# A change to a kernel

A Trainium2 kernel in raw Bass. Each change is traced through the code before it is run; then its result is given, and at the end why.

## The inputs

From the reference program:

~~~python
kernel_name = 'mk_flamingo_gated_d4_seqx_r4_73cd3e'
~~~

The reference program's inputs, by name, type and shape:

~~~text
x: float32 [16, 128, 256]
ctx_1024: float32 [16, 128, 256]
mask_BxSxS2_ik1: int32 [16, 128, 128]
g_xattn: float32 [4]
g_ffn: float32 [4]
L0_ffn_norm1_w: float32 [256]
L0_ffn_Wq: float32 [256, 256]
L0_ffn_Wk: float32 [256, 64]
L0_ffn_Wv: float32 [256, 64]
L0_ffn_Wo: float32 [256, 256]
L0_ffn_norm2_w: float32 [256]
L0_ffn_router_w: float32 [256, 8]
L0_ffn_router_b: float32 [8]
L0_ffn_W1: float32 [8, 256, 1024]
L0_ffn_b1: float32 [8, 1024]
L0_ffn_W2: float32 [8, 256, 1024]
L0_ffn_b2: float32 [8, 1024]
L0_ffn_W3: float32 [8, 1024, 256]
L0_ffn_b3: float32 [8, 256]
L1_xattn_Wq: float32 [256, 256]
L1_xattn_bq: float32 [256]
L1_xattn_Wk: float32 [256, 256]
L1_xattn_bk: float32 [256]
L1_xattn_Wv: float32 [256, 256]
L1_xattn_bv: float32 [256]
L1_xattn_Wo: float32 [256, 256]
L1_xattn_bo: float32 [256]
L1_ffn_sg_w: float32 [512, 256]
L1_ffn_su_w: float32 [512, 256]
L1_ffn_sd_w: float32 [256, 512]
L1_ffn_router_w: float32 [8, 256]
L1_ffn_routing_bias: float32 [8]
L1_ffn_wg: float32 [8, 512, 256]
L1_ffn_wu: float32 [8, 512, 256]
L1_ffn_wd: float32 [8, 256, 512]
L2_xattn_w_sim: float32 [768]
L2_xattn_b_sim: float32 [1]
L2_xattn_W_qv: float32 [1024, 256]
L2_xattn_b_qv: float32 [256]
L2_ffn_clip_x: float32 [1]
L2_ffn_clip_down: float32 [1]
L2_ffn_w_gate: float32 [704, 256]
L2_ffn_w_up: float32 [704, 256]
L2_ffn_w_down: float32 [256, 704]
L3_xattn_gamma: float32 [256]
L3_xattn_beta: float32 [256]
L3_ffn_Wg: float32 [4, 256]
L3_ffn_bg: float32 [4]
L3_ffn_Wi: float32 [1024, 256]
L3_ffn_Wo: float32 [256, 1024]
L3_ffn_A: float32 [4, 4, 256]
L3_ffn_B: float32 [4, 1024, 4]
~~~

## The kernel

This version passes the check below. Parts that the changes do not touch are left out, as marked.

~~~python
from contextlib import ExitStack
import numpy as np
import concourse.bass as bass
from concourse import mybir
ALU = mybir.AluOpType
ACT = mybir.ActivationFunctionType
AX = mybir.AxisListType.X
F32 = mybir.dt.float32
BF16 = mybir.dt.bfloat16
F32R = mybir.dt.float32r
I32 = mybir.dt.int32
U32 = mybir.dt.uint32
B, S, D = 16, 128, 256
P = 128
KD = D // P
T = B * S
NH, DH = 16, 16
NG = 4
LN_EPS = 1e-5
RMS_EPS = 1e-6
DECAY = 0.9
NEG_CAUSAL = -1e9
NEG_MASK = -9e15
BANK = 512
NB = 8
ROUND = 12582912.0
SLOTS = 256
WIDE, NARROW = 15, 9
ROUTED = WIDE + NARROW
CHUNKS = 2 * WIDE + NARROW
assert CHUNKS == (2 * T + 8 * (P - 1)) // P
TILE_KINDS = "BBSBBSBS" * 3
C_IDENT, C_DECAY, C_COS, C_SIN, C_CAUSAL, C_LESS, C_HEAD, C_IOTA, C_ROW, C_END = (
    0, 128, 256, 384, 512, 640, 768, 776, 792, 800)
def shape_constants():
    c = np.zeros((P, C_END), np.float32)
    t = np.arange(P)
    c[:, C_IDENT:C_IDENT + P] = np.eye(P)
    lag = t[None, :] - t[:, None]
    c[:, C_DECAY:C_DECAY + P] = np.where(lag >= 0, DECAY ** np.maximum(lag, 0).astype(np.float64), 0.0)
    half = D // 2
    power = 10000.0 ** (np.arange(half, dtype=np.float32) / np.float32(half)).astype(np.float64)
    theta = np.float32(1.0) / power.astype(np.float32)
    ang = t[:, None].astype(np.float32) * theta[None, :].astype(np.float32)
    c[:, C_COS:C_COS + half] = np.cos(ang.astype(np.float64))
# ... lines 46 to 52 stand in the diff
class Chain:
    def __init__(self, eng, sem):
        self.eng, self.sem, self.n = eng, sem, 0
    def step(self, ins):
        ins.then_inc(self.sem, 1)
        self.n += 1
    def wait(self):
        self.eng.wait_ge(self.sem, self.n)
def build(nc, I, out):
    top = ExitStack()
    names = {}
    layer_sems = []
    def sb_in(ctx, name, shape, dt=F32):
        return ctx.enter_context(nc.sbuf_tensor(name, shape, dt))
    def sem(name):
        names[name] = names.get(name, 0) + 1
        assert names[name] == 1, name
        handle = nc.alloc_semaphore(name=name)
        layer_sems.append(handle)
        return handle
    def end_layer():
        nc.clear_and_free_semaphores(list(layer_sems))
        nc.all_engine_barrier()
        layer_sems.clear()
    with top:
        X = sb_in(top, "X", [P, B, D])
        Z = sb_in(top, "Z", [P, B, D])
        CONST = sb_in(top, "CONST", [P, C_END])
        IDB = sb_in(top, "IDB", [P, P], BF16)
        GATES = sb_in(top, "GATES", [P, 8])
        STATS = sb_in(top, "STATS", [P, B, 6])
        MV = sb_in(top, "MV", [P, B, 2])
        RSTD = sb_in(top, "RSTD", [P, B])
        SMALL = sb_in(top, "SMALL", [P, 4, B])
        PS = top.enter_context(nc.psum_tensor("PS", [P, NB, BANK], F32))
        TOKENS = nc.dram_tensor("rows_by_token", (T, D), F32, kind="Internal").ap()
        YT = nc.dram_tensor("results_by_choice", (2 * T + CHUNKS * P, D), F32, kind="Internal").ap()
        ZT = None
        def new_zt(ctx):
            nonlocal ZT
            names["ZT"] = names.get("ZT", 0) + 1
            ZT = sb_in(ctx, f"ZT{names['ZT']}", [P, KD, T])
        IDENT = CONST[:, C_IDENT:C_IDENT + P]
        RND = sb_in(top, "RND", [P, 1])
        s_const = sem("const_loaded")
        s_ctx, s_ctxT = (nc.alloc_semaphore(name=n) for n in ("ctx_loaded", "ctxT_loaded"))
        context = ExitStack()
        CTX = sb_in(context, "CTX", [P, B, D])
        CTXT = sb_in(context, "CTXT", [P, KD, T])
        def stats(b, src):
            return nc.vector.bn_stats(STATS[:, b, :], src[:, b, :])
        def load():
            PARTS = 4
            s_x = [sem(f"x_loaded{n}") for n in range(PARTS)]
            s_xs, s_gate = sem("x_stats"), sem("gates_done")
            part = lambda n: slice(n * B // PARTS, (n + 1) * B // PARTS)
            with nc.Block() as block:
# ... lines 110 to 143 left out
        def layernorm(tag, rms=False, src=None, have_stats=False, turned=False, loads=()):
# ... lines 145 to 150 left out
            with nc.Block() as block:
# ... lines 152 to 216 left out
                def _(act):
# ... lines 218 to 220 left out
                    def normalise(h):
                        act.wait_ge(s_ok, h + 1)
                        for b in range(h * HB + 1, (h + 1) * HB, 2):
                            nc.scalar.activation(Z[:, b, :], src[:, b, :], ACT.Identity, bias=SMALL[:, 2, b:b + 1],
                                                 scale=RSTD[:, b:b + 1]).then_inc(s_za, 1)
# ... lines 226 to 329 left out
                        on_pool(pool)
        def cols_job(src, at, dst, c, n, bias=None):
            def empty(bank):
                target = dst[:, c, n * BANK:(n + 1) * BANK]
                if bias is None:
                    return nc.scalar.copy(target, bank)
                return nc.scalar.activation(target, bank, ACT.Identity, bias=bias[:, c:c + 1])
            return (src, at + c * P, P, None, "act", empty)
        def values_job(src, at, V, heads, n, r, bias=None):
            def empty(bank):
                target = V[:, n * (BANK // S) + r, :, 0:DH]
                rows = bank[:, 0:heads * DH].rearrange("p (h e) -> p h e", e=DH)
                if bias is None:
                    return nc.vector.tensor_copy(target, rows)
                return nc.vector.tensor_tensor(target, rows, bias.rearrange("p (h e) -> p h e", e=DH), ALU.add)
            return (src, at, heads * DH, r, "dve", empty)
        def decay_layer():
            with ExitStack() as c:
                SQ = sb_in(c, "l0x_SQ", [P, B, D])
                R = sb_in(c, "l0x_R", [P, B, D])
                s_sq, s_r, s_t, s_x, s_st = (sem(f"l0x_{n}") for n in ("sq", "r", "t", "x", "stats"))
                with nc.Block() as block:
                    @block.scalar
                    def _(act):
                        act.wait_ge(s_ctx, 16)
                        for j in range(B // 2):
                            nc.scalar.activation(SQ[:, 2 * j:2 * j + 2, :], CTX[:, 2 * j:2 * j + 2, :],
                                                 ACT.Square).then_inc(s_sq, 1)
                    @block.tensor
                    def _(pe):
                        for j in range(B // 2):
                            pe.wait_ge(s_sq, j + 1)
                            nc.tensor.matmul(PS[:, j, :], CONST[:, C_DECAY:C_DECAY + P], SQ[:, 2 * j:2 * j + 2, :],
                                             start=True, stop=True).then_inc(s_r, 1)
                    @block.vector
                    def _(dve):
                        def x_stats(j):
                            dve.wait_ge(s_x, j + 1)
                            for b in (2 * j, 2 * j + 1):
                                stats(b, X).then_inc(s_st, 1)
                        for j in range(B // 2):
                            two = slice(2 * j, 2 * j + 2)
                            dve.wait_ge(s_r, j + 1)
                            nc.vector.scalar_tensor_tensor(out=R[:, two, :],
                                                           in0=PS[:, j, :].rearrange("p (b d) -> p b d", b=2),
                                                           scalar=GATES[:, 0:1], in1=Z[:, two, :],
                                                           op0=ALU.mult, op1=ALU.mult).then_inc(s_t, 1)
                            if j >= 2:
                                x_stats(j - 2)
                        x_stats(B // 2 - 2)
                        x_stats(B // 2 - 1)
                    @block.gpsimd
                    def _(pool):
                        for j in range(B // 2):
                            two = slice(2 * j, 2 * j + 2)
                            pool.wait_ge(s_t, j + 1)
                            nc.gpsimd.tensor_tensor(X[:, two, :], X[:, two, :], R[:, two, :], ALU.add).then_inc(s_x, 1)
# ... lines 387 to 392 stand in the diff
                NM = sb_in(c, f"{tag}_NM", [P, ER, 8])
                RD = sb_in(c, f"{tag}_RD", [P, 2, NH])
                CM = sb_in(c, f"{tag}_CM", [P, 4, P], BF16)
                OS = sb_in(c, f"{tag}_OS", [P, BANK])
                names_ = ("cm", "kbd", "s", "max", "shifted", "exp", "turned", "pt", "pv", "rd", "ao", "clear", "os", "rows")
                (s_cm, s_kbd, s_s, s_max, s_shift, s_exp, s_turn, s_pt, s_pv, s_rd, s_ao, s_clear, s_os, s_row) = (
                    sem(f"{tag}_{n}") for n in names_)
                bank = lambda h, half: PS[:, 2 * (h % 2) + half, :]
                both = lambda h: PS[:, 2 * (h % 2):2 * (h % 2) + 2, :].rearrange("p u (g s) -> p (u g) s", s=P)
                TP = PS[:, 4:6, :].rearrange("p u n -> p (u n)")
                OT = PS[:, 6, :]
                O = PS[:, 7, :].rearrange("p (h e) -> p h e", e=32)
                STEPS = 2 * B
                with nc.Block() as block:
                    @block.gpsimd
                    def _(pool):
                        for h in range(STEPS):
                            b, chunk = h // 2, h % 2
                            if h >= KR:
                                pool.wait_ge(s_s, h - KR + 1)
                            nc.gpsimd.tensor_tensor(
                                KBD[:, h % KR, :, :],
                                KT[:, chunk, b * S:(b + 1) * S].rearrange("p (o s) -> p o s", o=1)
                                .broadcast_to([P, 4, S]),
                                CONST[:, C_HEAD:C_HEAD + 4].rearrange("p (h o) -> p h o", o=1)
                                .broadcast_to([P, 4, S]),
                                ALU.mult).then_inc(s_kbd, 1)
                    @block.tensor
                    def _(pe):
                        if causal:
                            pe.wait_ge(s_cm, 1)
                        def scores(h):
                            b, chunk = h // 2, h % 2
# ... lines 426 to 431 stand in the diff
                            for half in range(2):
                                rows = slice(64 * half, 64 * half + 64)
                                ins = nc.tensor.matmul(bank(h, half), QT[rows, chunk, b * S:(b + 1) * S],
# ... lines 435 to 441 stand in the diff
                                ins = nc.tensor.transpose(TP[:, n * P:(n + 1) * P],
                                                          E[:, h % ER, n * P:(n + 1) * P], IDENT)
                            ins.then_inc(s_turn, 1)
                        def values(h):
                            b, chunk = h // 2, h % 2
                            pe.wait_ge(s_pt, h + 1)
                            if h == 0:
                                pe.wait_ge(s_clear, 1)
                            if chunk == 0 and b >= 1:
                                pe.wait_ge(s_os, b)
                            for n in range(8):
                                head, slot, at = 8 * chunk + n, 2 * chunk + n // 4, 32 * (n % 4)
                                ins = nc.tensor.matmul(OT[at:at + DH + 1, slot * P:(slot + 1) * P],
                                                       V[:, b, head * groups // NH, :],
                                                       PT[:, h % PR, n * P:(n + 1) * P],
                                                       start=True, stop=True, skip_group_check=True)
                            ins.then_inc(s_pv, 1)
                        def turn_rows(b):
                            pe.wait_ge(s_os, b + 1)
                            if b >= 1:
                                pe.wait_ge(s_ao, b)
                            for slot in range(4):
                                ins = nc.tensor.transpose(PS[:, 7, slot * P:(slot + 1) * P],
                                                          OS[:, slot * P:(slot + 1) * P], IDENT)
                            ins.then_inc(s_row, 1)
                        for h in range(STEPS + 5):
                            if h < STEPS:
                                scores(h)
                            if h >= 6 and h % 2 == 0:
                                turn_rows((h - 6) // 2)
                            if 3 <= h < STEPS + 3:
                                turn(h - 3)
                            if 4 <= h < STEPS + 4:
                                values(h - 4)
                    @block.vector
                    def _(dve):
                        nc.vector.memset(OT, 0.0).then_inc(s_clear, 1)
                        if causal:
                            nc.vector.tensor_copy(
                                CM[:, :, :], CONST[:, C_CAUSAL:C_CAUSAL + P].rearrange("p (o s) -> p o s", o=1)
                                .broadcast_to([P, 4, P])).then_inc(s_cm, 1)
                        def largest(h):
                            dve.wait_ge(s_s, h + 1)
                            nc.vector.tensor_reduce(NM[:, h % ER, :], both(h), AX, ALU.max, negate=True).then_inc(s_max, 1)
                        def shift(h):
                            dve.wait_ge(s_max, h + 1)
# ... lines 488 to 495 stand in the diff
                            nc.vector.reciprocal(RD[:, b % 2, :], O[:, :, DH]).then_inc(s_rd, 1)
                        def norm(b):
                            dve.wait_ge(s_rd, b + 1)
                            nc.vector.tensor_tensor(
                                AO[:, b, :].rearrange("p (h e) -> p h e", e=DH), O[:, :, 0:DH],
                                RD[:, b % 2, :].rearrange("p (h o) -> p h o", o=1).broadcast_to([P, NH, DH]),
                                ALU.mult).then_inc(s_ao, 1)
                        for h in range(STEPS):
                            largest(h)
                            if h % 2 == 0 and h >= 6:
                                sums((h - 6) // 2)
                            shift(h)
                            if h % 2 == 0 and h >= 6:
                                norm((h - 6) // 2)
                        for b in range((STEPS - 8) // 2 + 1, B):
                            sums(b)
                            norm(b)
                    @block.scalar
                    def _(act):
                        def copy(h):
                            act.wait_ge(s_turn, h + 1)
                            if h >= PR:
                                act.wait_ge(s_pv, h - PR + 1)
                            nc.scalar.copy(PT[:, h % PR, :], TP).then_inc(s_pt, 1)
                        def columns(b):
                            act.wait_ge(s_pv, 2 * b + 2)
                            if b >= 1:
                                act.wait_ge(s_row, b)
                            nc.scalar.copy(OS[:, :], OT).then_inc(s_os, 1)
                        for h in range(STEPS + 4):
                            if 2 <= h < STEPS + 2:
                                copy(h - 2)
                            if h >= 4 and h % 2 == 0:
# ... lines 529 to 536 stand in the diff
                AO = sb_in(c, "l0a_AO", [P, B, D])
                with ExitStack() as c2:
                    V = sb_in(c2, "l0a_V", [P, B, NG, DH + 1])
                    QT = sb_in(c2, "l0a_QT", [P, KD, T])
                    KT = sb_in(c2, "l0a_KT", [P, KD, T])
                    with ExitStack() as c3:
                        W = sb_in(c3, "l0a_W", [P, KD, 2 * D + NG * DH])
                        XR = AO
                        with ExitStack() as c4:
                            ZS = sb_in(c4, "l0a_ZS", [P, B, 2, P])
                            TMP = sb_in(c4, "l0a_TMP", [P, 2, B, P])
                            N1 = sb_in(c4, "l0a_N1", [P, D])
                            CS = sb_in(c4, "l0a_CS", [P, 4, P])
                            RF = sb_in(c4, "l0a_RF", [P, 2, B])
                            s_w, s_n, s_st, s_var, s_sd, s_ok, s_cs, s_zs, s_za, s_p, s_xr, s_tr, s_td, s_ta = (
                                sem(f"l0a_{n}") for n in ("w", "norm_w", "steps", "var", "sd", "factors", "tables", "zs_dve",
                                                          "zs_act", "prod", "xr", "xr_turned", "zt_dve", "zt_act"))
                            with nc.Block() as block:
                                @block.sync
                                def _(sp):
                                    sp.dma_start(N1[:, :], I["norm1_rows"]).then_inc(s_n, 16)
                                    at = 0
                                    for w, n in (("L0_ffn_Wq", D), ("wk_rep", D), ("L0_ffn_Wv", NG * DH)):
                                        sp.dma_start(W[:, :, at:at + n],
                                                     I[w].rearrange("(k p) n -> p k n", p=P)).then_inc(s_w, 16)
                                        at += n
                                    sp.wait_ge(s_w, 48)
                                    sp.wait_ge(s_ctxT, 16)
                                HB = B // 2
                                half = lambda h: slice(h * HB, (h + 1) * HB)
                                apart = lambda b: X[:, b, :].rearrange("p (i two) -> p two i", two=2)
                                parity = lambda h, par: ZS[:, half(h), par, :]
                                table = lambda n: (CS[:, n, :].rearrange("p (o i) -> p o i", o=1)
                                                   .broadcast_to([P, HB, P]))
                                @block.vector
                                def _(dve):
                                    ch = Chain(dve, s_st)
                                    for b in range(B):
                                        ch.step(nc.vector.bn_aggr(MV[:, b, :], STATS[:, b, :]))
                                    ch.wait()
                                    nc.vector.tensor_scalar(SMALL[:, 0, :], MV[:, :, 1], LN_EPS, None, ALU.add).then_inc(s_var, 1)
                                    dve.wait_ge(s_n, 16)
                                    we = N1[:, :].rearrange("p (i two) -> p two i", two=2)
                                    for n, (tab, par) in enumerate(((C_COS, 0), (C_SIN, 1), (C_SIN, 0), (C_COS, 1))):
                                        nc.vector.tensor_tensor(CS[:, n, :], CONST[:, tab:tab + P], we[:, par, :],
                                                                ALU.mult).then_inc(s_cs, 1)
                                    dve.wait_ge(s_sd, 1)
                                    ch.step(nc.vector.reciprocal(RSTD[:, :], SMALL[:, 1, :]))
                                    ch.wait()
                                    ch.step(nc.vector.tensor_tensor(SMALL[:, 0, :], MV[:, :, 1], RSTD[:, :], ALU.mult))
                                    ch.wait()
                                    ch.step(nc.vector.tensor_tensor(SMALL[:, 0, :], SMALL[:, 0, :], RSTD[:, :], ALU.mult))
                                    ch.wait()
                                    nc.vector.tensor_scalar(SMALL[:, 0, :], SMALL[:, 0, :], RMS_EPS, None,
                                                            ALU.add).then_inc(s_var, 1)
                                    ch.step(nc.vector.scalar_tensor_tensor(out=SMALL[:, 2, :], in0=MV[:, :, 0], scalar=-1.0,
                                                                           in1=RSTD[:, :], op0=ALU.mult, op1=ALU.mult))
# ... lines 594 to 623 left out
                                def _(act):
# ... lines 625 to 628 left out
                                    for b in range(1, B, 2):
                                        nc.scalar.activation(ZS[:, b, :, :], apart(b), ACT.Identity, bias=RF[:, 1, b:b + 1],
                                                             scale=RF[:, 0, b:b + 1]).then_inc(s_za, 1)
# ... lines 632 to 645 left out
                        project("l0a_qkv", W[:, :, :], [ZT], lambda n: (
                            [cols_job(0, 0, QT, k, n) for k in range(KD)]
                            + [cols_job(0, D, KT, k, n) for k in range(KD)]
                            + [values_job(0, 2 * D, V, NG, n, r) for r in range(BANK // S)]), ones=V[:, :, :, DH],
# ... lines 650 to 697 left out
        def l1_tiles():
            for name, shape in (("V", [P, B, NH, DH + 1]), ("BC", [P, 2, KD]), ("WKV", [P, KD, 2 * D])):
# ... lines 700 to 713 left out
        class KeysValues:
# ... lines 715 to 737 left out
            def act(self, act, lo, hi):
                for u in range(lo, hi):
# ... lines 740 to 745 left out
                    else:
                        ins = nc.scalar.copy(l1["V"][:, n, :, 0:DH],
                                             self.bank(u)[:, 0:D].rearrange("p (h e) -> p h e", e=DH))
# ... lines 749 to 751 left out
        def l1_queries(QT, WO, BO):
            GR, GB = 4, 4
            with ExitStack() as c:
# ... lines 755 to 764 left out
                with nc.Block() as block:
# ... lines 766 to 815 left out
                    def _(act):
# ... lines 817 to 820 left out
                        def normalise(g):
                            act.wait_ge(s_ok, g + 1)
                            for b in range(GB * g, GB * (g + 1)):
                                nc.scalar.activation(Z[:, b, :], X[:, b, :], ACT.Identity, bias=SMALL[:, 2, b:b + 1],
                                                     scale=RSTD[:, b:b + 1]).then_inc(s_z, 1)
# ... lines 826 to 923 left out
        def top_two(s_chain_name, c, dve, SRC, M8, IX, IXF, OH, experts):
# ... lines 925 to 932 left out
            iota = CONST[:, C_IOTA:C_IOTA + experts].rearrange("p (o e) -> p o e", o=1).broadcast_to([P, B, experts])
            for k in range(2):
                c.step(nc.vector.tensor_tensor(
                    OH[:, k, :, :], iota,
                    IXF[:, :, k:k + 1].broadcast_to([P, B, experts]), ALU.is_equal))
            c.wait()
        def route(tag, RW, bias_rows, gating, gate, W12, ROWS, TAB, TE, weights, fill=None):
            E8 = 8
            with ExitStack() as c:
# ... lines 942 to 985 left out
                with nc.Block() as block:
# ... lines 987 to 1018 left out
                    def _(pool):
# ... lines 1020 to 1028 left out
                        for q in range(4):
                            pool.wait_ge(s_oa, q + 1)
                            nc.gpsimd.tensor_tensor(
                                OV[:, quarter(q), 1, :], OA[:, quarter(q), :],
                                CODE[:, quarter(q)].rearrange("p (n o) -> p n o", o=1).broadcast_to([P, QN, CH]),
                                ALU.mult).then_inc(s_oc, 1)
                    @block.scalar
                    def _(act):
# ... lines 1037 to 1039 left out
                        if gating == "softmax":
                            nc.scalar.activation(G[:, 0, :], G[:, 0, :], ACT.Exp).then_inc(s_a, 1)
                        else:
                            nc.scalar.activation(L[:, :, :], L[:, :, :], ACT.Exp, scale=-1.0).then_inc(s_a, 1)
# ... lines 1044 to 1052 left out
                    def _(dve):
                        c = Chain(dve, s_dve)
                        dve.wait_ge(s_log, 1)
                        ins = nc.vector.tensor_tensor(
                            L[:, :, :], logits,
                            bias_rows.rearrange("p (o e) -> p o e", o=1).broadcast_to([P, B, E8]), ALU.add)
# ... lines 1059 to 1118 left out
                        expert_row = lambda t, n: t.rearrange("p (o e) -> p o e", o=1).broadcast_to([P, n, t.shape[1]])
                        tile_col = lambda t, n: t.rearrange("p (t o) -> p t o", o=1).broadcast_to([P, t.shape[1], n])
# ... lines 1121 to 1137 left out
                        over_e = lambda t: t.rearrange("p (o e) -> p o e", o=1).broadcast_to([P, B, E8])
# ... lines 1139 to 1179 left out
                        row = lambda t, n: t.rearrange("p (o n) -> p o n", o=1).broadcast_to([P, QN, n])
                        col = lambda t, n: t.rearrange("p (n o) -> p n o", o=1).broadcast_to([P, QN, n])
# ... lines 1182 to 1186 left out
                        if weights.bias:
                            c.step(nc.vector.tensor_tensor(
                                weights.PICK[:, :, :],
                                CONST[:, C_ROW:C_ROW + 8].rearrange("p (o f) -> p o f", o=1).broadcast_to([P, NARROW, 8]),
# ... lines 1191 to 1244 left out
        def expert_tiles(tag, weights, TAB, fill=None, place=None):
# ... lines 1246 to 1248 left out
            RING = 4
# ... lines 1250 to 1270 left out
            with ExitStack() as c:
                UH = sb_in(c, f"{tag}_UH", [P, RING, KD, 2, P], F32R)
                UL = sb_in(c, f"{tag}_UL", [P, RING, KD, 2, P], F32R)
                DH = sb_in(c, f"{tag}_DH", [P, RING, D], F32R)
                DL = sb_in(c, f"{tag}_DL", [P, RING, D], F32R)
# ... lines 1276 to 1291 left out
                (s_uh, s_ul, s_dh, s_dl, s_turn, s_ch, s_cl, s_up_done, s_silu, s_hr, s_ht, s_hh, s_hl, s_y,
# ... lines 1293 to 1302 left out
                with nc.Block(no_gpsimd_drain=True) as block:
# ... lines 1304 to 1327 left out
                    def _(pe):
                        def turn(t):
# ... lines 1330 to 1336 left out
                            ins.then_inc(s_turn, 1)
                        def up(t, f):
# ... lines 1339 to 1357 left out
                            else:
# ... lines 1359 to 1364 left out
                                if bias:
                                    s = small_index(t)
                                    ins = nc.tensor.matmul(half, PICK[:, s, f:f + 1].broadcast_to([P, P]), BROW[:, :],
# ... lines 1368 to 1374 left out
                        def down(t, f):
# ... lines 1376 to 1382 left out
                            for r in range(R(t)):
                                for p, (h, w) in enumerate(((HH, DH), (HH, DL), (HL, DH))):
# ... lines 1385 to 1405 left out
                    def _(act):
# ... lines 1407 to 1415 left out
                        def down_high(n):
                            t, f = divmod(n, NF)
                            if 0 <= t < tiles:
# ... lines 1419 to 1422 left out
                                nc.scalar.copy(DH[:, f % RING, :], DN[:, t % 2, f, :]).then_inc(s_dh, 1)
# ... lines 1424 to 1446 left out
                        def cols_high(t):
                            act.wait_ge(s_turn, t + 1)
# ... lines 1449 to 1474 left out
                    def _(dve):
# ... lines 1476 to 1515 left out
                        def out_rows(t):
# ... lines 1517 to 1520 left out
                            nc.vector.tensor_tensor(
                                Y[:, t % 2, 0:R(t), :], yb(t),
                                BD[:, t % 2, :].rearrange("p (o d) -> p o d", o=1).broadcast_to([P, R(t), D]),
# ... lines 1524 to 1541 left out
                    def _(pool):
                        def gather(t):
                            if t >= 2:
                                pool.wait_ge(s_turn, t - 1)
# ... lines 1546 to 1562 left out
                        for t in range(tiles):
                            for f in range(NF):
                                pool.wait_ge(s_dh, count(t, f) + 1)
                                nc.gpsimd.tensor_tensor(DL[:, f % RING, :], DN[:, t % 2, f, :],
                                                        DH[:, f % RING, :].bitcast(F32), ALU.subtract).then_inc(s_dl, 1)
# ... lines 1568 to 1574 left out
        class Combine:
            RING = 8
# ... lines 1577 to 1605 left out
        def l0_moe():
# ... lines 1607 to 1612 left out
            with ExitStack() as c1:
# ... lines 1614 to 1616 left out
                with ExitStack() as c2:
# ... lines 1618 to 1626 left out
                    with nc.Block() as block:
# ... lines 1628 to 1641 left out
                        def _(pool):
                            nc.gpsimd.memset(l1["V"][:, :, :, DH], 1.0).then_inc(s_one, 1)
# ... lines 1644 to 1699 left out
        class SharedExpert:
            def __init__(self, c, tag, FF, gate):
                self.FF, self.gate = FF, gate
                self.UH, self.UL = (sb_in(c, f"{tag}_U{n}", [P, KD, 2, FF], F32R) for n in "HL")
                self.DH, self.DL = (sb_in(c, f"{tag}_D{n}", [P, FF // P, D], F32R) for n in "HL")
            def run(self, tag, lo, hi, split=None, on_sp=None, combine=None):
                UH, UL, DH, DL = self.UH, self.UL, self.DH, self.DL
# ... lines 1707 to 1709 left out
                with ExitStack() as c:
# ... lines 1711 to 1724 left out
                    with nc.Block() as block:
# ... lines 1726 to 1730 left out
                        def _(pe):
                            def down(n):
                                for r in range(R):
# ... lines 1734 to 1742 left out
                                    passes = [(h, w, f) for f in range(NF) for h, w in ((HH, DH), (HH, DL), (HL, DH))]
# ... lines 1744 to 1766 left out
                        def _(act):
# ... lines 1768 to 1778 left out
                            if split:
                                for k in range(KD):
                                    nc.scalar.copy(UH[:, k, :, :], split[0][:, k, :, :]).then_inc(s_wh, 1)
                                nc.scalar.copy(DH[:, :, :], split[1][:, :, :]).then_inc(s_wh, 1)
# ... lines 1783 to 1793 left out
                        def _(dve):
# ... lines 1795 to 1810 left out
                            if split:
# ... lines 1812 to 1816 left out
                                nc.vector.tensor_tensor(DL[:, :, :], split[1][:, :, :], DH[:, :, :].bitcast(F32),
# ... lines 1818 to 1846 left out
        def rows_softmax(tag, QT, extra_col, E, NMAX, mask=None, scale=1.0):
            with ExitStack() as c:
                RS = sb_in(c, f"{tag}_RS", [P, 2, B])
                LG = sb_in(c, f"{tag}_LG", [P, 4, S]) if mask else None
                s_s, s_max, s_exp, s_u, s_rec, s_e, s_m = (
                    sem(f"{tag}_{n}") for n in ("scores", "max", "exp", "extra", "recip", "softmax", "masked"))
                W = S + (1 if extra_col else 0)
                with nc.Block() as block:
                    @block.tensor
                    def _(pe):
                        for b in range(B):
                            if b >= 4:
                                pe.wait_ge(s_exp, b - 3)
# ... lines 1860 to 1869 left out
                    def _(dve):
                        for b in range(B):
# ... lines 1872 to 1875 left out
                            if mask:
                                if b >= 4:
                                    dve.wait_ge(s_exp, b - 3)
                                nc.vector.scalar_tensor_tensor(out=LG[:, b % 4, :], in0=logits, scalar=scale,
# ... lines 1880 to 1885 left out
                            nc.vector.tensor_reduce(NMAX[:, b:b + 1], logits, AX, ALU.max,
                                                    negate=True).then_inc(s_max, 1)
                        dve.wait_ge(s_exp, B)
                        nc.vector.reciprocal(RS[:, 1, :], RS[:, 0, :]).then_inc(s_rec, 1)
                        dve.wait_ge(s_rec, 1)
                        nc.vector.tensor_tensor(
                            E[:, :, :], E[:, :, :],
                            RS[:, 1, :].rearrange("p (b o) -> p b o", o=1).broadcast_to([P, B, S]),
                            ALU.mult).then_inc(s_e, 1)
                    @block.scalar
                    def _(act):
                        for b in range(B):
                            act.wait_ge(s_max, b + 1)
                            src = LG[:, b % 4, :] if mask else PS[:, b % 4, 0:S]
                            nc.scalar.activation(E[:, b, :], src, ACT.Exp, bias=NMAX[:, b:b + 1],
                                                 accum_out=RS[:, 0, b:b + 1]).then_inc(s_exp, 1)
        def turn_squares(tag, E, ET):
            s_tr, s_ev = sem(f"{tag}_turned"), sem(f"{tag}_copied")
            with nc.Block() as block:
                @block.tensor
                def _(pe):
                    for b in range(B):
                        ins = nc.tensor.transpose(PS[:, b // 4, (b % 4) * S:(b % 4 + 1) * S], E[:, b, :], IDENT)
# ... lines 1909 to 1948 left out
        def l2_attention():
# ... lines 1950 to 1953 left out
            with ExitStack() as c:
# ... lines 1955 to 1959 left out
                E = sb_in(c, "l2a_E", [P, B, S])
# ... lines 1961 to 1964 left out
                NM = sb_in(c, "l2a_NM", [P, B])
# ... lines 1966 to 1975 left out
                (s_bq, s_st, s_var, s_sd, s_ok, s_zd, s_za, s_g, s_gc, s_tr, s_zt, s_zw, s_s, s_max, s_exp, s_rec,
# ... lines 1977 to 1989 left out
                with nc.Block() as block:
# ... lines 1991 to 1998 left out
                    def _(pe):
# ... lines 2000 to 2013 left out
                        def scores(b):
                            pe.wait_ge(s_zw, 2 * b + 2)
                            if b >= 1:
                                pe.wait_ge(s_exp, b)
# ... lines 2018 to 2021 left out
                        def turn_e(b):
# ... lines 2023 to 2025 left out
                            nc.tensor.transpose(ebank, E[:, b, :], IDENT).then_inc(s_etr, 1)
# ... lines 2027 to 2156 left out
                    def _(act):
# ... lines 2158 to 2160 left out
                        def normalise(b):
                            act.wait_ge(s_ok, 1 if b < HEAD else 2)
                            nc.scalar.activation(Z[:, b, :], X[:, b, :], ACT.Identity, bias=SMALL[:, 2, b:b + 1],
                                                 scale=RSTD[:, b:b + 1]).then_inc(s_za, 1)
                        def weighted(b):
                            act.wait_ge(s_zt, b + 1)
                            for k in range(KD):
                                nc.scalar.activation(ZW[:, k, tok(b)], ZT[:, k, tok(b)], ACT.Identity,
                                                     bias=WC[:, 1, k:k + 1], scale=WC[:, 2, k:k + 1]).then_inc(s_zw, 1)
                        def exponential(b):
                            act.wait_ge(s_max, b + 1)
                            nc.scalar.activation(E[:, b, :], sbank, ACT.Exp, bias=NM[:, b:b + 1],
                                                 accum_out=RS[:, 0, b:b + 1]).then_inc(s_exp, 1)
                        def scale(b):
                            act.wait_ge(s_rec, b + 1)
                            nc.scalar.mul(E[:, b, :], E[:, b, :], RS[:, 1, b:b + 1]).then_inc(s_sc, 1)
# ... lines 2177 to 2182 left out
                        def batt(g):
# ... lines 2184 to 2186 left out
                            nc.scalar.activation(BT[:, g % 2, :], small[0:GROUP, 0:S], ACT.Exp, bias=BR[:, g, 0:1],
# ... lines 2188 to 2206 left out
                        def next_normalise(n, lo, hi):
                            act.wait_ge(f2["s_ok"], n + 1)
                            act.wait_ge(s_bar, hi // GROUP)
                            for b in range(lo, hi):
                                nc.scalar.activation(Z[:, b, :], X[:, b, :], ACT.Identity, bias=SMALL[:, 2, b:b + 1],
                                                     scale=RSTD[:, b:b + 1]).then_inc(f2["s_z_act"], 1)
# ... lines 2213 to 2219 left out
                        for t in range(STEPS):
# ... lines 2221 to 2224 left out
                            if 2 <= t < B + 2:
                                scale(t - 2)
# ... lines 2227 to 2236 left out
                            if t == 4:
                                act.wait_ge(f2["s_loaded"], 48)
                                nc.scalar.activation(f2["CL"][:, :], f2["CL"][:, :], ACT.Exp,
                                                     scale=-1.0).then_inc(f2["s_clip_exp"], 1)
# ... lines 2241 to 2253 left out
                    def _(dve):
# ... lines 2255 to 2261 left out
                        def largest(b):
                            dve.wait_ge(s_s, b + 1)
                            nc.vector.tensor_reduce(NM[:, b:b + 1], sbank, AX, ALU.max, negate=True).then_inc(s_max, 1)
                        def recip(b):
                            dve.wait_ge(s_exp, b + 1)
# ... lines 2267 to 2270 left out
                        def best(g):
                            dve.wait_ge(s_max, GROUP * (g + 1))
                            dve.wait_ge(s_ld, 64)
                            nc.vector.tensor_scalar(MF[:, GROUP * g:GROUP * (g + 1)], NM[:, GROUP * g:GROUP * (g + 1)],
# ... lines 2275 to 2303 left out
                        def prepare(t):
# ... lines 2305 to 2341 left out
                            if t == 16:
                                nc.vector.tensor_tensor(
                                    f2["DG"][:, :, :],
                                    CONST[:, C_IDENT:C_IDENT + P].rearrange("p (o d) -> p o d", o=1).broadcast_to([P, KD, P]),
                                    WS[:, 0, NW2:].rearrange("p (k o) -> p k o", o=1).broadcast_to([P, KD, P]),
# ... lines 2347 to 2426 left out
        def l2_ffn():
            CL, SX, FS, SD, UPT, DNT = (f2[n] for n in ("CL", "SX", "FS", "SD", "UPT", "DNT"))
            NBLK, BT = T // BANK, BANK // P
            with ExitStack() as c:
# ... lines 2431 to 2457 left out
                with nc.Block() as block:
# ... lines 2459 to 2497 left out
                    def _(act):
                        def round_z(n):
                            if n >= 2:
                                act.wait_ge(s_zw, n - 1)
                            nc.scalar.activation(TZ[:, n % 2, :], zrows(n), ACT.Identity, scale=SX[:, 1:2],
# ... lines 2503 to 2510 left out
                        def silu(u):
# ... lines 2512 to 2515 left out
                            nc.scalar.activation(SG[0:m, u % 2, :], gate(u), ACT.Silu, scale=FS[0:m, ch:ch + 1]).then_inc(s_s, 1)
# ... lines 2517 to 2534 left out
                        for n in range(NBLK):
                            for q in range(4):
                                part = piece(H, n, q)
                                nc.scalar.activation(part, part, ACT.Identity, scale=SH[0:part.shape[0], 1:2],
# ... lines 2539 to 2620 left out
        def l3_attention():
            HEAD, PARTS = 4, 4
            PB = B // PARTS
            with ExitStack() as c:
# ... lines 2625 to 2627 left out
                E = sb_in(c, "l3a_E", [P, B, S])
                ET = sb_in(c, "l3a_ET", [P, B, S])
                NM = sb_in(c, "l3a_NM", [P, 2, B])
# ... lines 2631 to 2637 left out
                (s_gl, s_st, s_var, s_sd, s_ok, s_zd, s_za, s_ng, s_gb, s_tr, s_ztd, s_zta, s_s, s_max, s_sh, s_exp, s_rec,
# ... lines 2639 to 2645 left out
                def both(eng, b, even, odd):
                    eng.wait_ge(odd if b % 2 else even, b // 2 + 1)
                with nc.Block() as block:
# ... lines 2649 to 2655 left out
                    def _(pe):
                        def turn(b):
                            both(pe, b, s_zd, s_za)
                            if b >= 2:
                                both(pe, b - 2, s_ztd, s_zta)
# ... lines 2661 to 2663 left out
                        def scores(b):
                            pe.wait_ge(s_ng, b // PB + 1)
                            both(pe, b, s_ztd, s_zta)
                            if b >= 2:
                                pe.wait_ge(s_exp, b - 1)
# ... lines 2669 to 2673 left out
                        def turn_e(b):
                            pe.wait_ge(s_exp, b + 1)
                            if b >= 2:
                                pe.wait_ge(s_et, b - 1)
                            nc.tensor.transpose(ebank(b), E[:, b, :], IDENT).then_inc(s_etr, 1)
# ... lines 2679 to 2693 left out
                    def _(act):
# ... lines 2695 to 2697 left out
                        def normalise(b):
                            act.wait_ge(s_ok, 1 if b < HEAD else 2)
                            nc.scalar.activation(Z[:, b, :], X[:, b, :], ACT.Identity, bias=SMALL[:, 2, b:b + 1],
                                                 scale=RSTD[:, b:b + 1]).then_inc(s_za, 1)
# ... lines 2702 to 2704 left out
                        def exponential(b):
                            act.wait_ge(s_sh, b + 1)
                            nc.scalar.activation(E[:, b, :], sbank(b), ACT.Exp, bias=NM[:, 1, b:b + 1], scale=D ** -0.5,
                                                 accum_out=RS[:, 0, b:b + 1]).then_inc(s_exp, 1)
# ... lines 2709 to 2726 left out
                        for b in range(B):
                            nc.scalar.activation(Z[:, b, :], Y[:, b, :], ACT.Identity, bias=SMALL[:, 2, b:b + 1],
                                                 scale=RSTD[:, b:b + 1]).then_inc(s_hat, 1)
                    @block.gpsimd
                    def _(pool):
                        pool.wait_ge(s_gb, 1)
                        for b in range(B):
                            both(pool, b, s_zd, s_za)
# ... lines 2735 to 2740 left out
                    def _(dve):
# ... lines 2742 to 2753 left out
                        def largest(b):
                            dve.wait_ge(s_s, b + 1)
                            nc.vector.tensor_reduce(NM[:, 0, b:b + 1], sbank(b), AX, ALU.max, negate=True).then_inc(s_max, 1)
                            dve.wait_ge(s_max, b + 1)
                            nc.vector.tensor_scalar(NM[:, 1, b:b + 1], NM[:, 0, b:b + 1], D ** -0.5, None,
                                                    ALU.mult).then_inc(s_sh, 1)
                        def recip(b):
                            dve.wait_ge(s_exp, b + 1)
# ... lines 2762 to 2803 left out
        def l3_ffn():
# ... lines 2805 to 2808 left out
            RING, HELD = 6, 4
            RS = 2 * 32 + E4 * RK
            NG3 = E4 + E4 * RK
            with ExitStack() as c:
# ... lines 2813 to 2862 left out
                with nc.Block() as block:
# ... lines 2864 to 2975 left out
                    def _(act):
# ... lines 2977 to 2979 left out
                        def normalise(b):
                            act.wait_ge(s_ok, 1 if b < FIRST else 2)
                            nc.scalar.activation(Z[:, b, :], X[:, b, :], ACT.Identity, bias=SMALL[:, 2, b:b + 1],
                                                 scale=RSTD[:, b:b + 1]).then_inc(s_za, 1)
# ... lines 2984 to 2986 left out
                        def exponential(g):
                            act.wait_ge(s_lg, g + 1)
                            nc.scalar.activation(LG[:, group[g], :], LG[:, group[g], :], ACT.Exp).then_inc(s_ex, 1)
# ... lines 2990 to 3049 left out
                    def _(pool):
                        def diagonal(n):
# ... lines 3052 to 3054 left out
                            nc.gpsimd.tensor_tensor(
                                DG[:, n % 2, :, :],
                                IDENT.rearrange("p (o s) -> p o s", o=1).broadcast_to([P, R, P]),
                                RT[:, 1, n * R:(n + 1) * R].rearrange("p (b o) -> p b o", o=1).broadcast_to([P, R, P]),
# ... lines 3059 to 3077 left out
                    def _(dve):
                        ch = Chain(dve, s_st)
                        col = lambda v, n: v.rearrange("p (b o) -> p b o", o=1).broadcast_to([P, v.shape[1], n])
# ... lines 3081 to 3086 left out
                        def shifted(g):
                            v = group[g]
                            dve.wait_ge(s_l, 1 if g == 0 else 4)
                            ch.step(nc.vector.tensor_tensor(
                                LG[:, v, :], low[g][:, :, 0:E4],
                                BG[:, :].rearrange("p (o e) -> p o e", o=1).broadcast_to([P, v.stop - v.start, E4]), ALU.add))
# ... lines 3093 to 3114 left out
                        def choose(g):
# ... lines 3116 to 3120 left out
                            iota = CONST[:, C_IOTA:C_IOTA + E4].rearrange("p (o e) -> p o e", o=1).broadcast_to([P, nb, E4])
                            for k in range(2):
                                ch.step(nc.vector.tensor_tensor(
                                    OH[:, k, v, :], iota, IXF[:, v, k:k + 1].broadcast_to([P, nb, E4]), ALU.is_equal))
                            ch.wait()
                            for k in range(2):
                                ch.step(nc.vector.tensor_tensor(
                                    LW[:, k, v, :].rearrange("p b (e r) -> p b e r", e=E4),
                                    low[g][:, :, E4:].rearrange("p b (e r) -> p b e r", e=E4),
                                    OH[:, k, v, :].rearrange("p b (e o) -> p b e o", o=1).broadcast_to([P, nb, E4, RK]),
# ... lines 3131 to 3226 left out
def kernel(**inputs):
# ... lines 3228 to 3232 left out
    rows = lambda v: _np.ascontiguousarray(_np.broadcast_to(v.reshape(1, -1), (P, v.size)))
    cols = lambda v: v.reshape(-1, P).T
    arrays = {
# ... lines 3236 to 3243 left out
        "wk_rep": _np.repeat(a["L0_ffn_Wk"].reshape(D, NG, 1, DH), NH // NG, axis=2).reshape(D, D),
# ... lines 3245 to 3265 left out
    arrays["l0_b3_rows"] = _np.broadcast_to(a["L0_ffn_b3"][:, None, :], (8, P, D))
# ... lines 3267 to 3303 left out
~~~

## The check

Each version is built for the chip and then run in the instruction-level simulator with its race detector on. The run must end, and the outputs must be finite and agree with the reference within bounds. A version can fail by a data race, a semaphore race, a deadlock, NaN or inf, wrong values, a read of memory that it has not written, or a refusal by the build. The simulator fills memory that was never written with NaN and refuses most reads of bytes that still belong to an earlier tile.

## Change 1, to the kernel above

~~~diff
--- before.py
+++ after.py
@@ -46,7 +46,7 @@
     c[:, C_SIN:C_SIN + half] = np.sin(ang.astype(np.float64))
     c[:, C_CAUSAL:C_CAUSAL + P] = np.where(t[None, :] > t[:, None], NEG_CAUSAL, 0.0)
     c[:, C_LESS:C_LESS + P] = t[:, None] < t[None, :]
-    c[:, C_HEAD:C_HEAD + 4] = (t[:, None] % 64) // DH == np.arange(4)[None, :]
+    c[:, C_HEAD:C_HEAD + 4] = ((t[:, None] % 64) // DH == np.arange(4)[None, :]) * DH ** -0.5
     c[:, C_IOTA:C_IOTA + 16] = np.arange(16)[None, :]
     c[:, C_ROW:C_ROW + 8] = (t[:, None] % 64 - np.arange(8)[None, :]) / 8.0
     return c
@@ -387,6 +387,7 @@
         def attention_core(tag, QT, KT, V, AO, groups, causal):
             with ExitStack() as c:
                 ER, PR, KR = 4, 2, 3
+                SHIFTED = 7
                 KBD = sb_in(c, f"{tag}_KBD", [P, KR, 4, P])
                 E = sb_in(c, f"{tag}_E", [P, ER, 2 * BANK])
                 PT = sb_in(c, f"{tag}_PT", [P, PR, 2 * BANK])
@@ -426,6 +427,7 @@
                             pe.wait_ge(s_kbd, h + 1)
                             if h >= 2:
                                 pe.wait_ge(s_shift, h - 1)
+                                pe.wait_ge(s_exp, 2 * (h - 2) + 1)
                             if causal:
                                 for half in range(2):
                                     nc.tensor.matmul(bank(h, half), IDB[:, :], CM[:, :, :], start=True, stop=False)
@@ -435,7 +437,7 @@
                                                        KBD[rows, h % KR, :, :], start=not causal, stop=True)
                             ins.then_inc(s_s, 1)
                         def turn(h):
-                            pe.wait_ge(s_exp, h + 1)
+                            pe.wait_ge(s_exp, 2 * (h + 1))
                             if h >= 1:
                                 pe.wait_ge(s_pt, h)
                             for n in range(8):
@@ -488,8 +490,8 @@
                             if h >= ER:
                                 dve.wait_ge(s_turn, h - ER + 1)
                             nc.vector.tensor_tensor(
-                                E[:, h % ER, :].rearrange("p (g s) -> p g s", s=P), both(h),
-                                NM[:, h % ER, :].rearrange("p (g o) -> p g o", o=1).broadcast_to([P, 8, P]),
+                                E[:, h % ER, 0:SHIFTED * P].rearrange("p (g s) -> p g s", s=P), both(h)[:, 0:SHIFTED, :],
+                                NM[:, h % ER, 0:SHIFTED].rearrange("p (g o) -> p g o", o=1).broadcast_to([P, SHIFTED, P]),
                                 ALU.add).then_inc(s_shift, 1)
                         def sums(b):
                             dve.wait_ge(s_row, b + 1)
@@ -529,8 +531,10 @@
                                 columns((h - 4) // 2)
                             if h < STEPS:
                                 act.wait_ge(s_shift, h + 1)
-                                nc.scalar.activation(E[:, h % ER, :], E[:, h % ER, :], ACT.Exp,
-                                                     scale=DH ** -0.5).then_inc(s_exp, 1)
+                                nc.scalar.activation(E[:, h % ER, SHIFTED * P:8 * P], both(h)[:, SHIFTED, :], ACT.Exp,
+                                                     bias=NM[:, h % ER, SHIFTED:8]).then_inc(s_exp, 1)
+                                nc.scalar.activation(E[:, h % ER, 0:SHIFTED * P], E[:, h % ER, 0:SHIFTED * P],
+                                                     ACT.Exp).then_inc(s_exp, 1)
         def l0_attention():
             with ExitStack() as c:
                 new_zt(c)
~~~

### Trace

1. The diff, in order.
   - `C_HEAD` columns 768..771: the 0/1 head mask becomes 0/0.25 (`DH ** -0.5`, DH = 16).
   - `SHIFTED = 7`, a Python constant.
   - `scores(h)`: extra PE wait `s_exp >= 2*(h-2)+1`. It guards PSUM banks 0,1 (even h) or 2,3 (odd h).
   - `turn(h)`: wait becomes `s_exp >= 2*(h+1)`.
   - `shift(h)`: DVE covers groups 0..6 of E slot h%4, columns 0..895, from `both(h)[:, 0:7, :]` and NM columns 0..6.
   - ACT: one in-place Exp becomes two. The first reads PSUM group 7 with bias `NM[:, h % ER, 7:8]` and writes E columns 896..1023. The second is in place on 0..895. Each adds 1 to `s_exp`, and `scale` is gone.

2. Arithmetic. Before: exp(0.25*(s - max)). Now KBD = KT * 0.25 on its head's rows, so the matmul gives s/4 (a power of two, hence exact scaling). `tensor_reduce(... ALU.max, negate=True)` gives -max/4. Groups 0..6 become exp(s/4 - max/4) through the DVE add. Group 7 is exp(1*s/4 + bias) with the same NM entry; the Trainium skill's ScalarE page gives func(scale*in + bias). All eight groups agree with the old formula.

3. Does the causal mask lose force? `CM` still comes from C_CAUSAL (-1e9, as bf16) and is added by an IDB matmul that does not pass through KBD. Formerly the exponent was about -2.5e8, now about -1e9; both give 0. The diagonal entry is unmasked, so every row has a finite maximum. Row sums stay positive and `reciprocal` is safe.

4. Is the scaled mask used anywhere else? The printed code reads C_HEAD only in the KBD product. Both layers go through this one `attention_core` with the same DH. Uses in omitted lines cannot be judged. The right side of the assignment is boolean times float, stored to float32 as 0.25 exactly.

5. Shapes. `both(h)` merges two 512-column banks into [128, 8, 128]; `[:, 0:7, :]` is [128,7,128]. E `0:896` split by 128 is [128,7,128], and NM `0:7` broadcasts to [128,7,128]. Group 7 is columns 384..511 of bank 2*(h%2)+1, giving [128,128]. The output 896:1024 is [128,128], and the bias is [128,1] fp32 in SBUF. ScalarE may read PSUM. DVE keeps one PSUM tensor input. No operand is illegal and no buffer grows.

6. Does E get written in full before `turn` reads it? For h=0 ACT raises `s_exp` to 1 (group 7), then 2 (groups 0..6). `turn(0)` waits for 2. For h=15 the values are 31 and 32, and turn(15) waits for 32. For h=31 they are 63 and 64, and the wait is 64. The ACT queue is strict FIFO and all increments are on one engine. The final count requires both completions whatever their individual timing.

7. Is the odd threshold in `scores` truly the first Exp of h-2? scores(2) waits for 1, scores(3) for 3, scores(17) for 31, scores(31) for 59. Step 29 gives 59 and 60. The preceding total through step h-3 is 2*(h-2). The next increment is the group 7 Exp of h-2, issued first in its step on the strict FIFO queue. The second Exp does not touch PSUM, so it need not be covered. The PE write to the bank therefore follows the ACT read, and `s_shift >= h-1` still covers DVE.

8. PSUM bank collisions: ACT and DVE now both read bank 2*(h%2)+1. ACT waits `s_shift >= h+1`, incremented by the completed DVE shift, so the DVE read is finished. The next DVE access to that bank is largest(h+2), behind `s_s >= h+3`. That follows scores(h+2), whose wait is `s_exp >= 2*h+1`. For h=1 (bank 3): the next PE write is scores(3), waiting for 3. Meanwhile largest(2) reads banks 0,1. TP occupies 4,5, OT 6 and O 7. No two engines overlap on a score bank.

9. NM now has a reader on ACT. Is it written before the read? shift(h) follows `dve.wait_ge(s_max, h + 1)`, and ACT waits on shift(h), so the reduction has landed. Is it overwritten too early? largest(4) rewrites slot 0 after `s_s >= 5`; scores(4) waited for `s_exp >= 5`, which is past the Exp of step 0. The same distance holds for largest(31): scores(31) waited for 59, while step 27's bias read ended by 55.

10. E's group 7 slot is now written by ACT without its own wait on `s_turn`. For h=4, DVE waits `s_turn >= 1` before shift(4), and ACT waits `s_shift >= 5`. The transpose read of slot 0 thus precedes the ACT write through DVE. Step 31 likewise inherits `s_turn >= 28`. Groups 0..6 have the same chain, and the in-place Exp needs shift(h), which it waits for. The two Exps write disjoint columns.

11. Can the new PE wait close a cycle? scores(h) needs ACT iteration h-2. Before its Exp that iteration runs copy(h-4), needing turn(h-4), which PE issues in iteration h-1, and `s_pv >= h-5`, earlier still. For even h it runs columns((h-6)/2), needing `s_pv >= h-4`, that is values(h-5), in PE iteration h-1; and `s_row >= (h-6)/2`, from turn_rows((h-8)/2) in PE iteration h-2. All precede scores(h).
   - Middle trip h=10: Exp(8) follows copy(6), which needs turn(6) in PE iteration 9; columns(2) needs `s_pv >= 6`, values(5) in PE iteration 9; and `s_row >= 2`, turn_rows(1) in PE iteration 8.
   - shift(8) on DVE follows sums(1), which needs `s_row >= 2`, also PE iteration 8, and `s_turn >= 5`, turn(4) in iteration 7.
   - turn_rows(1) in PE iteration 8 needs `s_os >= 2`, columns(1) in ACT iteration 6, and `s_ao >= 1`, norm(0) in DVE iteration 6.
   - Last trip h=31: Exp(29) needs copy(27), from turn(27) in PE iteration 30. No cycle.

12. At the start, h=0 and 1 have no PE reuse wait, as no earlier score exists in this block. At the tail, turn(31) waits 64, the exact total. Every other printed wait on `s_exp` in this function was changed; same-named semaphores elsewhere are separate objects with their own tags.

13. No fault follows from the printed lines. The riskiest new access is the ACT read of group 7 directly from the score bank after DVE's release. It is closed by `pe.wait_ge(s_exp, 2 * (h - 2) + 1)` against reuse and by `act.wait_ge(s_shift, h + 1)` against DVE. The forecast is that the version passes, with an unseen user of the head mask as the remaining doubt.

Verdict before the run: it passes the check (chance of passing: 95 in 100).

### Result

The version passed the check. It also gave the right result on a Trainium2 chip.

## Why change 1 passed

A near version failed with a data race:

~~~text
PsumBankConflict: PSUM bank conflict (core 0): Activation READ(PS) and the earlier DVE READ(PS) both use PSUM bank 1, partitions 0-31, and nothing orders them: the earlier instruction is DVE instruction #142 and engine Activation is only synchronized with DVE instructions through #141.
Prior Instruction I-1671 : DVE TensorTensor wait:S[l0a_max]>=1 out=[dt.float32@l0a_E_set:[[4096, 128], [1, 896]]] in=[dt.float32@PS_set:[[4096, 128], [1, 896]], dt.float32@l0a_NM_set:[[32, 128], [1, 7], [0, 128]]] op=AluOpType.add  update:S[l0a_shifted]++1
[cut]
~~~

From that version to this one:

~~~diff
--- before.py
+++ after.py
@@ -531,10 +531,7 @@
                                 columns((h - 4) // 2)
                             if h < STEPS:
-                                act.wait_ge(s_max, h + 1)
-                                if h >= ER:
-                                    act.wait_ge(s_turn, h - ER + 1)
+                                act.wait_ge(s_shift, h + 1)
                                 nc.scalar.activation(E[:, h % ER, SHIFTED * P:8 * P], both(h)[:, SHIFTED, :], ACT.Exp,
                                                      bias=NM[:, h % ER, SHIFTED:8]).then_inc(s_exp, 1)
-                                act.wait_ge(s_shift, h + 1)
                                 nc.scalar.activation(E[:, h % ER, 0:SHIFTED * P], E[:, h % ER, 0:SHIFTED * P],
                                                      ACT.Exp).then_inc(s_exp, 1)
~~~

The near version broke at group 7. DVE's `shift(h)` reads groups 0..6 of `both(h)`, and ACT reads `both(h)[:, SHIFTED, :]`. The columns are disjoint, but groups 4..7 share one bank (bank 1 for even h, bank 3 for odd h).

`act.wait_ge(s_shift, h + 1)` now stands before the PSUM read, and `shift(h)` raises `s_shift` only on completion. In the near version the waits directly before that read were `act.wait_ge(s_max, h + 1)` and, from `h >= ER` on, `act.wait_ge(s_turn, h - ER + 1)`; neither covers `shift(h)`. The message shows exactly this: ACT was synchronised through DVE instruction #141, likely the reduction. The unordered read is #142, the `TensorTensor` that waits for `l0a_max` and updates `l0a_shifted`, and the pair meets in bank 1.

The deciding rule is in the message and in the Trainium skill's PSUM page: two engines on one bank and quadrant collide even when both read and the columns differ. On the chip such overlap is an error with wrong data; the near version on a chip is not run.

The moved wait also replaces the removed `s_turn` wait, since `shift(h)` passed `dve.wait_ge(s_turn, h - ER + 1)` first. PE reuse is held off by `pe.wait_ge(s_exp, 2 * (h - 2) + 1)`.

The trace in hindsight. The forecast was right. Step 8 decided it: it puts ACT's bank read after the completed shift, the order that the near version lacked. Steps 6 and 7 recount correctly: 31 for `scores(17)`, 59 for `scores(31)`, 64 for `turn(31)`. Steps 9 and 10 hold for NM and E slot reuse, and step 11's trips at h=10 and h=31 check out. Step 4's "Both layers go through this one `attention_core` with the same DH" rests on left-out lines, since no call is printed. The simulator and chip results settle, for this check, the doubt about an unseen user of the head mask.

To carry over. When part of a PSUM tile's reading moves from one engine to another, compare the accesses by bank and quadrant, not by column. Check that the second reader waits for the first reader's completion, not only for the producer or an earlier reduction.
